# A change to a kernel

A Trainium2 kernel in Tile for eight cores. Each change is traced through the code before it is run; then its result is given, and at the end why.

## The inputs

From the reference program:

~~~python
kernel_name = 'mk_flamingo_gated_d1_seqx_r8_c07e05'
~~~

The reference program's inputs, by name, type and shape, before any split over the cores:

~~~text
x: bfloat16 [16, 56, 128]
ctx_1024: bfloat16 [16, 1500, 128]
g_xattn: bfloat16 [1]
g_ffn: bfloat16 [1]
L0_xattn_Wq: bfloat16 [128, 128]
L0_xattn_bq: bfloat16 [128]
L0_xattn_Wk: bfloat16 [128, 128]
L0_xattn_bk: bfloat16 [128]
L0_xattn_Wv: bfloat16 [128, 128]
L0_xattn_bv: bfloat16 [128]
L0_xattn_Wo: bfloat16 [128, 128]
L0_xattn_bo: bfloat16 [128]
L0_ffn_W1: bfloat16 [8, 128, 512]
L0_ffn_b1: bfloat16 [8, 512]
L0_ffn_W2: bfloat16 [8, 512, 128]
L0_ffn_b2: bfloat16 [8, 128]
L0_ffn_Wr: bfloat16 [128, 8]
L0_ffn_br: bfloat16 [8]
~~~

## The kernel

This version passes the check below.

~~~python
import ml_dtypes
import numpy as np
import concourse.tile as tile
from concourse import mybir
BF = mybir.dt.bfloat16
F32 = mybir.dt.float32
AF = mybir.ActivationFunctionType
ALU = mybir.AluOpType
AX = mybir.AxisListType
L, D, H, DK, E, HID = 56, 128, 16, 8, 8, 512
NB = 2
T = NB * L
EPS = 1e-5
def input_shard_spec():
    return {
        "x": (("core_a", "core_b", "hbm"), None, None),
        "ctx_1024": (("core_a", "core_b", "hbm"), None, None),
    }
def _spectral_rows():
    freq = np.concatenate([np.arange(29), np.arange(1, 28)])
    is_sin = np.arange(56) >= 29
    weight = np.where((freq == 0) | (freq == 28), 1.0, 2.0)
    return freq, is_sin, weight
def _tables():
    freq, is_sin, weight = _spectral_rows()
    n = np.arange(L)
    ang = 2 * np.pi * np.outer(n, freq) / L
    cos, sin = np.cos(ang), np.sin(ang)
    f1 = np.where(is_sin, -sin, cos)
    f2 = np.where(is_sin, cos, sin)
    fwd = np.zeros((128, 2, 128))
    icorr = np.zeros((128, NB, 2, L))
    sfwd = np.zeros((128, 2, 2, 128))
    iout = np.zeros((128, 2, T))
    edc = np.zeros((128, 128))
    for b in range(NB):
        r = slice(64 * b, 64 * b + 56)
        t = slice(L * b, L * b + L)
        fwd[t, 0, r], fwd[t, 1, r] = f1, f2
        icorr[r, b, 0] = (weight * cos).T / (L * DK)
        icorr[r, b, 1] = -(weight * sin).T / (L * DK)
        iout[r, 0, t] = (weight * cos).T / L
        iout[r, 1, t] = -(weight * sin).T / L
        edc[0, 64 * b] = L
        for j in range(2):
            m = min(32, L - 32 * j)
            sfwd[32 * b : 32 * b + m, j, 0, r] = f1[32 * j : 32 * j + m]
            sfwd[32 * b : 32 * b + m, j, 1, r] = f2[32 * j : 32 * j + m]
    eye = np.eye(128)
    cen = eye - 1.0 / 128
    ones = np.zeros((128, T))
    ones[0] = 1.0
    early = fwd.reshape(128, -1)
    late = np.concatenate(
        [
            icorr.reshape(128, -1),
            sfwd.reshape(128, -1),
            iout.reshape(128, -1),
            cen,
            eye,
            edc,
            ones,
        ],
        axis=1,
    )
    return early.astype(ml_dtypes.bfloat16), late.astype(ml_dtypes.bfloat16)
def kernel(tc: tile.TileContext, ins: dict, outs: list) -> None:
    nc = tc.nc
    out = outs[0]
    early_np, late_np = _tables()
    early_d = nc.inline_tensor(early_np, name="dft_early")
    late_d = nc.inline_tensor(late_np, name="dft_late")
    with (
        tc.sbuf_pool(name="w", bufs=1) as wp,
        tc.sbuf_pool(name="work", bufs=1) as sp,
        tc.psum_pool(name="ps", bufs=1) as pp,
    ):
        x = wp.tile([T, D], BF, name="x")
        ctx = wp.tile([T, D], BF, name="ctx")
        fwd = wp.tile([128, 2, 128], BF, name="fwd")
        late = wp.tile([128, late_np.shape[1]], BF, name="late")
        wq = wp.tile([128, D], BF, name="wq")
        wk = wp.tile([128, D], BF, name="wk")
        wv = wp.tile([128, D], BF, name="wv")
        wob = wp.tile([128, 2, D], BF, name="wob")
        wr = wp.tile([128, E], BF, name="wr")
        rows = wp.tile([128, 3, D], BF, name="rows")
        brow = wp.tile([128, E], BF, name="brow")
        b2row = wp.tile([128, E, D], BF, name="b2row")
        b1 = wp.tile([128, HID], BF, name="b1")
        gts = wp.tile([128, 2], BF, name="gts")
        w1 = wp.tile([128, E, HID], BF, name="w1")
        w2 = wp.tile([128, E, 4, D], BF, name="w2")
        negh = wp.tile([T, 1], F32, name="negh")
        nc.sync.dma_start(out=x[:], in_=ins["x"][:].rearrange("b l d -> (b l) d"))
        for b in range(NB):
            nc.scalar.dma_start(out=ctx[L * b : L * b + L, :], in_=ins["ctx_1024"][b, 0:L, :])
        nc.sync.dma_start(out=fwd[:], in_=early_d[:].rearrange("p (s r) -> p s r", s=2))
        nc.sync.dma_start(out=wk[:], in_=ins["L0_xattn_Wk"][:, :])
        nc.scalar.dma_start(out=wq[:], in_=ins["L0_xattn_Wq"][:, :])
        nc.sync.dma_start(out=late[:], in_=late_d[:, :])
        nc.sync.dma_start(out=wv[:], in_=ins["L0_xattn_Wv"][:, :])
        nc.sync.dma_start(out=wob[:, 0, :], in_=ins["L0_xattn_Wo"][:, :])
        w1v = ins["L0_ffn_W1"][:].rearrange("e d h -> d e h")
        w2v = ins["L0_ffn_W2"][:].rearrange("e (p c) d -> p e c d", c=4)
        for e0 in range(0, E, 4):
            nc.sync.dma_start(out=w1[:, e0 : e0 + 4, :], in_=w1v[:, e0 : e0 + 4, :])
            nc.sync.dma_start(out=w2[:, e0 : e0 + 4], in_=w2v[:, e0 : e0 + 4])
        nc.gpsimd.memset(negh[:], -0.5)
        nc.gpsimd.memset(rows[:], 0.0)
        nc.gpsimd.memset(wob[:, 1, :], 0.0)
        nc.gpsimd.memset(b1[:], 0.0)
        nc.gpsimd.memset(brow[:], 0.0)
        nc.gpsimd.memset(b2row[:], 0.0)
        for i, n in enumerate(("L0_xattn_bq", "L0_xattn_bk", "L0_xattn_bv")):
            nc.gpsimd.dma_start(out=rows[0:1, i, :], in_=ins[n][:].unsqueeze(0))
        nc.gpsimd.dma_start(out=wob[0:1, 1, :], in_=ins["L0_xattn_bo"][:].unsqueeze(0))
        nc.gpsimd.dma_start(out=b1[0:E, :], in_=ins["L0_ffn_b1"][:, :])
        nc.gpsimd.dma_start(out=gts[:, 0:1], in_=ins["g_xattn"][:].unsqueeze(0).to_broadcast([128, 1]))
        nc.gpsimd.dma_start(out=gts[:, 1:2], in_=ins["g_ffn"][:].unsqueeze(0).to_broadcast([128, 1]))
        nc.gpsimd.dma_start(out=wr[:], in_=ins["L0_ffn_Wr"][:, :])
        nc.gpsimd.dma_start(out=brow[0:1, :], in_=ins["L0_ffn_br"][:].unsqueeze(0))
        nc.gpsimd.dma_start(out=b2row[0:1], in_=ins["L0_ffn_b2"][:].unsqueeze(0))
        o = 0
        def cut(width):
            nonlocal o
            o += width
            return late[:, o - width : o]
        icorr = cut(NB * 2 * L).rearrange("p (b c t) -> p b c t", b=NB, c=2)
        sfwd = cut(512).rearrange("p (j s r) -> p j s r", j=2, s=2)
        iout = cut(2 * T).rearrange("p (c t) -> p c t", c=2)
        cen_eye = late[:, o : o + 256]
        cut(128)
        eye = cut(128)
        edc = cut(128)
        ones = cut(T)
        def bank(tag, shape, dtype=F32, bufs=1):
            return pp.tile(shape, dtype, name=tag, tag=tag, bufs=bufs)
        st = sp.tile([T, 6], F32, name="st")
        mv = sp.tile([T, 2], F32, name="mv")
        ve = sp.tile([T, 1], F32, name="ve")
        rstd = sp.tile([T, 1], F32, name="rstd")
        xn = sp.tile([T, D], BF, name="xn")
        nc.vector.bn_stats(out=st[:], in_=x[:])
        nc.vector.bn_aggr(out=mv[:], in_=st[:])
        nc.vector.tensor_scalar(out=ve[:], in0=mv[:, 1:2], scalar1=EPS, scalar2=None, op0=ALU.add)
        nc.gpsimd.tensor_tensor(out=rstd[:], in0=ve[:], in1=negh[:], op=ALU.pow)
        nc.vector.tensor_scalar(
            out=xn[:], in0=x[:], scalar1=mv[:, 0:1], scalar2=rstd[:], op0=ALU.subtract, op1=ALU.mult
        )
        tg = sp.tile([128, 2], F32, name="tg")
        nc.scalar.activation(tg[:], gts[:], AF.Tanh)
        zk_p = bank("h", [128, 256], bufs=4)
        nc.tensor.matmul(zk_p[:], ctx[:], fwd[0:T].rearrange("p s r -> p (s r)"), start=True, stop=True)
        zk = sp.tile([128, 2, 128], BF, name="zk")
        nc.scalar.copy(zk[:].rearrange("p s r -> p (s r)"), zk_p[:])
        kv_p = bank("h", [128, 3, 128], bufs=4)
        for s in range(2):
            nc.tensor.matmul(kv_p[:, s, :], zk[:, s, :], wk[:], start=s == 0, stop=False)
            if s == 0:
                nc.tensor.matmul(kv_p[:, s, :], edc, rows[:, 1, :], start=False, stop=False)
        nc.tensor.matmul(kv_p[:, 2, :], zk[:, 0, :], wv[:], start=False, stop=False)
        nc.tensor.matmul(kv_p[:, 2, :], edc, rows[:, 2, :], start=False, stop=True)
        kv = sp.tile([128, 3, 128], BF, name="kv")
        nc.scalar.copy(kv[:], kv_p[:])
        zq_p = bank("h", [128, 128], bufs=4)
        nc.tensor.matmul(zq_p[:], xn[:], fwd[0:T, 0, :], start=True, stop=True)
        zq = sp.tile([128, 128], BF, name="zq")
        nc.scalar.copy(zq[:], zq_p[:])
        q_p = bank("h", [128, 128], bufs=4)
        nc.tensor.matmul(q_p[:], zq[:], wq[:], start=True, stop=False)
        nc.tensor.matmul(q_p[:], edc, rows[:, 0, :], start=False, stop=True)
        prod = sp.tile([128, 2, H, DK], F32, name="prod")
        nc.vector.tensor_tensor(
            out=prod[:].rearrange("p c h d -> p c (h d)"),
            in0=q_p[:].unsqueeze(1).to_broadcast([128, 2, 128]),
            in1=kv[:, 0:2, :],
            op=ALU.mult,
        )
        ps = sp.tile([128, 2, 32], BF, name="ps")
        nc.gpsimd.memset(ps[:], 0.0)
        with nc.allow_low_precision(reason="bf16 spectrum"):
            nc.vector.tensor_reduce(out=ps[:, :, 0:H], in_=prod[:], op=ALU.add, axis=AX.X)
        corr = bank("s", [64, L], bufs=2)
        for b in range(NB):
            for c in range(2):
                nc.tensor.matmul(
                    corr[32 * b : 32 * b + 32, :], ps[:, c, :], icorr[:, b, c, :], start=c == 0, stop=c == 1
                )
        nmax = sp.tile([64, 1], F32, name="nmax")
        top = sp.tile([64, 8], F32, name="top")
        ex = sp.tile([64, L], F32, name="ex")
        sm = sp.tile([64, L], F32, name="sm")
        ssum = sp.tile([64, 1], F32, name="ssum")
        srec = sp.tile([64, 1], F32, name="srec")
        sn = sp.tile([64, 64], BF, name="sn")
        st_ = sp.tile([128, 2, 32], BF, name="st_")
        nc.gpsimd.memset(sn[:], 0.0)
        nc.gpsimd.memset(st_[:], 0.0)
        nc.vector.tensor_reduce(out=nmax[:], in_=corr[:], op=ALU.max, axis=AX.X, negate=True)
        nc.vector.max(out=top[:], in_=corr[:])
        nc.scalar.activation(ex[:], corr[:], AF.Exp, bias=nmax[:])
        nc.vector.scalar_tensor_tensor(
            out=sm[:], in0=corr[:], scalar=top[:, 3:4], in1=ex[:], op0=ALU.is_ge, op1=ALU.mult, accum_out=ssum[:]
        )
        nc.vector.reciprocal(srec[:], ssum[:])
        nc.vector.tensor_scalar(out=sn[:, 0:L], in0=sm[:], scalar1=srec[:], scalar2=None, op0=ALU.mult)
        nc.vector.transpose(out=st_[0:64].rearrange("p j h -> p (j h)"), in_=sn[:])
        s_p = bank("s", [128, 2, H], bufs=2)
        for s in range(2):
            for j in range(2):
                nc.tensor.matmul(s_p[:, s, :], sfwd[:, j, s, :], st_[:, j, 0:H], start=s + j == 0, stop=s + j == 2)
        pv = sp.tile([128, 2, H, DK], BF, name="pv")
        for c in range(2):
            nc.vector.tensor_tensor(
                out=pv[:, c],
                in0=s_p[:, c].unsqueeze(2).to_broadcast([128, H, DK]),
                in1=kv[:, 2, :].rearrange("p (h d) -> p h d", h=H),
                op=ALU.mult,
            )
        ot_p = bank("s", [128, T], bufs=2)
        for c in range(2):
            nc.tensor.matmul(
                ot_p[:], pv[:, c].rearrange("p h d -> p (h d)"), iout[:, c, :], start=c == 0, stop=c == 1
            )
        ot = sp.tile([128, T], BF, name="ot")
        nc.scalar.activation(ot[:], ot_p[:], AF.Copy, scale=tg[:, 0:1])
        xt_p = bank("h", [128, T], BF, bufs=4)
        nc.tensor.transpose(xt_p[:], x[:], eye[0:T, 0:T])
        xt = sp.tile([128, T], BF, name="xt")
        nc.scalar.copy(xt[:], xt_p[:])
        wom = sp.tile([128, 2], F32, name="wom")
        nc.vector.tensor_reduce(out=wom[:], in_=wob[:], op=ALU.add, axis=AX.X)
        wcat = sp.tile([128, 2, 2, D], BF, name="wcat")
        for i in range(2):
            nc.vector.scalar_tensor_tensor(
                out=wcat[:, i, 0, :],
                in0=wom[:, i : i + 1].to_broadcast([128, D]),
                scalar=-1.0 / D,
                in1=wob[:, i, :],
                op0=ALU.mult,
                op1=ALU.add,
            )
        nc.gpsimd.tensor_copy(wcat[:, :, 1, :], wob[:])
        tgrow = sp.tile([128, T], BF, name="tgrow")
        nc.gpsimd.tensor_scalar(out=tgrow[:], in0=ones, scalar1=tg[:, 0:1], scalar2=None, op0=ALU.mult)
        x1_p = bank("s", [T, 2, D], bufs=2)
        x1f = x1_p[:].rearrange("p s d -> p (s d)")
        nc.tensor.matmul(x1f, xt[:], cen_eye, start=True, stop=False)
        nc.tensor.matmul(x1f, tgrow[:], wcat[:, 1].rearrange("p s d -> p (s d)"), start=False, stop=False)
        nc.tensor.matmul(x1f, ot[:], wcat[:, 0].rearrange("p s d -> p (s d)"), start=False, stop=True)
        x1c = sp.tile([T, D], F32, name="x1c")
        sq = sp.tile([T, D], F32, name="sq")
        ssq = sp.tile([T, 1], F32, name="ssq")
        v2 = sp.tile([T, 1], F32, name="v2")
        r2 = sp.tile([T, 1], F32, name="r2")
        x2n = sp.tile([T, D], BF, name="x2n")
        nc.scalar.activation(sq[:], x1_p[:, 0, :], AF.Square, accum_out=ssq[:])
        nc.vector.tensor_scalar(out=v2[:], in0=ssq[:], scalar1=1.0 / D, scalar2=EPS, op0=ALU.mult, op1=ALU.add)
        nc.gpsimd.tensor_tensor(out=r2[:], in0=v2[:], in1=negh[:], op=ALU.pow)
        nc.vector.tensor_scalar(out=x2n[:], in0=x1_p[:, 0, :], scalar1=r2[:], scalar2=None, op0=ALU.mult)
        acc = sp.tile([T, D], F32, name="acc")
        nc.scalar.copy(acc[:], x1_p[:, 1, :])
        xt2_p = bank("s", [128, T], BF, bufs=2)
        nc.tensor.transpose(xt2_p[:], x2n[:], eye[0:T, 0:T])
        xt2 = sp.tile([128, T], BF, name="xt2")
        nc.vector.tensor_copy(xt2[:], xt2_p[:])
        h_ps = []
        for e in range(E):
            h_p = bank("h", [128, 4, T], bufs=4)
            for c in range(4):
                nc.tensor.matmul(
                    h_p[:, c, :],
                    b1[:].rearrange("p (q c) -> p c q", c=4)[:, c, :],
                    eye[:, e : e + 1].to_broadcast([128, T]),
                    start=c == 0,
                    stop=False,
                )
            h_ps.append(h_p)
        lg = bank("s", [T, E], bufs=2)
        hs = []
        for e in range(E):
            for c in range(4):
                nc.tensor.matmul(
                    h_ps[e][:, c, :],
                    w1[:, e, :].rearrange("p (q c) -> p c q", c=4)[:, c, :],
                    xt2[:],
                    start=False,
                    stop=c == 3,
                )
            if e == 0:
                nc.tensor.matmul(lg[:], xt2[:], wr[:], start=True, stop=False)
                nc.tensor.matmul(lg[:], ones, brow[:], start=False, stop=True)
            h_s = sp.tile([128, 4, T], BF, name="h_s", bufs=3)
            nc.scalar.activation(h_s[:], h_ps[e][:], AF.Gelu)
            hs.append(h_s)
            if e == 0:
                t2 = sp.tile([T, 8], F32, name="t2")
                nmid = sp.tile([T, 1], F32, name="nmid")
                th = sp.tile([T, E], F32, name="th")
                mk = sp.tile([T, E], F32, name="mk")
                u = sp.tile([T, E], F32, name="u")
                us = sp.tile([T, 1], F32, name="us")
                ur = sp.tile([T, 1], F32, name="ur")
                wt = sp.tile([T, E], F32, name="wt")
                nc.vector.max(out=t2[:], in_=lg[:])
                nc.vector.tensor_scalar(
                    out=nmid[:], in0=t2[:, 0:1], scalar1=t2[:, 1:2], scalar2=-0.5, op0=ALU.add, op1=ALU.mult
                )
                nc.scalar.activation(th[:], lg[:], AF.Tanh, bias=nmid[:])
                nc.vector.tensor_scalar(out=mk[:], in0=lg[:], scalar1=t2[:, 1:2], scalar2=None, op0=ALU.is_ge)
                nc.vector.scalar_tensor_tensor(
                    out=u[:], in0=th[:], scalar=1.0, in1=mk[:], op0=ALU.add, op1=ALU.mult, accum_out=us[:]
                )
                nc.vector.reciprocal(ur[:], us[:])
                nc.vector.tensor_scalar(
                    out=wt[:], in0=u[:], scalar1=ur[:], scalar2=tg[0:T, 1:2], op0=ALU.mult, op1=ALU.mult
                )
        mine = sp.tile([128, D], BF, name="mine")
        nc.gpsimd.memset(mine[:], 0.0)
        for e in range(E):
            o_p = bank("o", [T, D], bufs=2)
            dst = o_p[:]
            nc.tensor.matmul(dst, ones, b2row[:, e, :], start=True, stop=False)
            for c in range(4):
                nc.tensor.matmul(dst, hs[e][:, c, :], w2[:, e, c, :], start=False, stop=c == 3)
            nc.vector.scalar_tensor_tensor(
                out=mine[0:T, :] if e == E - 1 else acc[:],
                in0=dst,
                scalar=wt[:, e : e + 1],
                in1=acc[:],
                op0=ALU.mult,
                op1=ALU.add,
            )
        every = sp.tile([128, 8, D], BF, name="every")
        with tc.collective(replica_groups=[list(range(8))], shared_outs=[every[:]], sems=1) as cc:
            (recv,) = cc.sems
            cc.remote_dma_broadcast_einops(every[:], mine[:], remote_sem=recv, repeat="R p f -> S p R f")
            cc.wait_inc(recv, 16, acquire=[every[:]])
        nc.sync.dma_start(out=out[:].rearrange("(r b) l d -> (b l) r d", r=8), in_=every[0:T])
~~~

## The check

Each version is built for the chip and then run in the instruction-level simulator with its race detector on. The run must end, and the outputs must be finite and agree with the reference within bounds. A version can fail by a data race, a semaphore race, a deadlock, NaN or inf, wrong values, a read of memory that it has not written, or a refusal by the build. The simulator fills memory that was never written with NaN and refuses most reads of bytes that still belong to an earlier tile. Tile gives a tile its slot at its first write; tiles of one tag take their slots in the order in which the code first writes them, while other ready work may be reordered; a deadlock over slots is found when the kernel is built.

## Change 1, to the kernel above

~~~diff
--- before.py
+++ after.py
@@ -2,6 +2,7 @@
 import numpy as np
 import concourse.tile as tile
 from concourse import mybir
+from concourse.libnrt import PhysicalAddress, get_dma_mask_from_physical, logical_to_physical_core_id
 BF = mybir.dt.bfloat16
 F32 = mybir.dt.float32
 AF = mybir.ActivationFunctionType
@@ -106,6 +107,10 @@
         for e0 in range(0, E, 4):
             nc.sync.dma_start(out=w1[:, e0 : e0 + 4, :], in_=w1v[:, e0 : e0 + 4, :])
             nc.sync.dma_start(out=w2[:, e0 : e0 + 4], in_=w2v[:, e0 : e0 + 4])
+        land = nc.dram_tensor("land", [8, T, D], BF)
+        blank = wp.tile([128, 7 * D], BF, name="blank")
+        nc.vector.memset(blank[:], 0.0)
+        nc.sync.dma_start(out=land[:].rearrange("r (q j) d -> (r q) (j d)", j=7), in_=blank[:])
         nc.gpsimd.memset(negh[:], -0.5)
         nc.gpsimd.memset(rows[:], 0.0)
         nc.gpsimd.memset(wob[:, 1, :], 0.0)
@@ -332,9 +337,27 @@
                 op0=ALU.mult,
                 op1=ALU.add,
             )
-        every = sp.tile([128, 8, D], BF, name="every")
-        with tc.collective(replica_groups=[list(range(8))], shared_outs=[every[:]], sems=1) as cc:
+        with tc.collective(replica_groups=[list(range(8))], shared_outs=[land[:]], sems=1) as cc:
             (recv,) = cc.sems
-            cc.remote_dma_broadcast_einops(every[:], mine[:], remote_sem=recv, repeat="R p f -> S p R f")
-            cc.wait_inc(recv, 16, acquire=[every[:]])
-        nc.sync.dma_start(out=out[:].rearrange("(r b) l d -> (b l) r d", r=8), in_=every[0:T])
+            for arm in tc.SwitchCoreId([mybir.EngineType.Pool]):
+                rank = arm.logical % 8
+                base = arm.logical - rank
+                total = 0
+                for r in range(8):
+                    src = logical_to_physical_core_id(base + r, arm.node_id_4)
+                    dst = logical_to_physical_core_id(base, arm.node_id_4)
+                    mask = get_dma_mask_from_physical(src, dst)
+                    total += bin(mask).count("1")
+                    if r == rank:
+                        pa = PhysicalAddress.from_phys(dst, node_id=arm.node_id_4)
+                        cc.remote_dma(
+                            land[rank],
+                            mine[0:T, :],
+                            remote_sem=recv,
+                            dma_engine_mask=mask,
+                            pid=pa.pnc,
+                            routing_id=pa.rid,
+                        )
+                if rank == 0:
+                    cc.wait_inc(recv, total, acquire=[land[:]])
+        nc.sync.dma_start(out=out[:].rearrange("(r b) l d -> r (b l) d", r=8), in_=land[:])
~~~

### Trace

1. Hunks, in order.
- Imports: three helpers for physical addresses and engine masks.
- Setup: DRAM tensor `land` [8, 112, 128] BF, SBUF tile `blank` [128, 896] BF in pool `w`, a Vector memset of it, and a sync-queue DMA that zeroes `land`.
- Tail: the SBUF tile `every` and the broadcast go. A collective over `land` opens, with a Pool switch on core id, one `remote_dma` per core into the base core's `land[rank]`, and a wait on rank 0 only. The output DMA reads `land` with a new rearrange. No PSUM bank or PSUM tag changes.

2. Shapes of the zero fill. In `land[:].rearrange("r (q j) d -> (r q) (j d)", j=7)`, 112 = 16·7, so q = 16, r q = 128 and j d = 896. `blank` is [128, 7·128] = [128, 896], so the shapes agree. The row stride of r is 112·128 = 14336 and that of q is 896; 16·896 = 14336, so r and q merge into one dimension. All 8·112·128 = 114688 elements are written, and 128·896 = 114688. Nothing in `land` is left unwritten.

3. First write of `blank`. `nc.vector.memset(blank[:], 0.0)` covers the whole tile before the DMA that reads it, and Tile tracks that read after write. `blank` takes 1792 bytes per partition in a bufs=1 pool, while `every` gave back 2048. Space does not grow.

4. Neighbours of the added instructions. On the Vector queue the memset waits on nothing and stands ahead of `bn_stats`. On the sync queue the fill follows the `w1` and `w2` loads. Neither depends on anything later, so no cycle starts here.

5. Loop over r, rank 0. `base = 0`, and r runs 0 to 7. At r = 0, `src == dst`, the mask is taken and `total` grows by its popcount; `r == rank` holds, so core 0 sends `mine[0:T, :]` to its own `land[0]`. For r = 1..7 only `total` grows. After the loop `total` is the sum of eight popcounts, and `cc.wait_inc(recv, total, acquire=[land[:]])` is issued.

6. Loop, rank 3. `base = 3 - 3 = 0`. At r = 0, 1, 2 only `total` changes. At r = 3 the mask from `src` to `dst` is computed and the send to `land[3]` is issued with that mask. At r = 4..7 nothing is sent. `rank == 0` is false, so there is no wait. Rank 7 does the same with its send on the last trip.

7. Does the wait count match the increments? Each sender uses the same `mask` expression that rank 0 counts, with the same `base` and the same node id. If a remote DMA raises the remote semaphore once per engine in its mask, the sum is exact. The Trainium skill's DMA page says that each participating engine's last descriptor posts a strongly ordered +1, landing after that engine's data; it states this for the generated DMAs and does not spell out `remote_dma`. The old literal 16 for eight senders fits two engines each. An early pass from partial completions cannot occur, because `recv` is used once and the wait asks for the full sum. The body of `remote_dma` is not printed.

8. Can a sender's `recv` be left uneven on ranks 1 to 7? Every `dst` is `base`, so only core 0's `recv` is raised. The other seven neither receive nor wait. No wait there hangs, and no increment there is unconsumed.

9. Could core 0's zero fill land after a peer's remote write? The fill is a sync DMA on core 0 and the peer's write comes from another core. The link between them is `shared_outs=[land[:]]`: a collective has ready signals that peers wait for, and naming `land` there places the fill, an earlier write of those bytes, before core 0's ready signal. If Tile tracks the raw DRAM tensor as it tracks the DRAM tensors at the other DMAs, the fill is ordered. The internals of `tc.collective` are left out.

10. Are the eight remote writes disjoint? `land[rank]` is [112, 128], 28672 bytes, at offset rank·28672. Ranks 0 to 7 fill the tensor without overlap, so eight concurrent writers do not collide.

11. Source operand. `mine[0:T, :]` is [112, 128] BF, written at e = 7 by `out=mine[0:T, :] if e == E - 1 else acc[:]`. The source and destination shapes are equal and there is no cast. Partitions 112 to 127 are no longer sent, and nothing needs them. Remote DMA into HBM is a recognised form: the Trainium skill's page on hangs counts a remote DMA into HBM among remote writes. Its transpose hazard needs a crossbar DMA transpose. The transposes here run on TensorE and VectorE, which closes that point.

12. Output on core 0. `out` [16, 56, 128] under `"(r b) l d -> r (b l) d"` is [8, 112, 128], the shape of `land`. Row t = 56·b + l of rank r goes to batch 2r + b, position l. The old form sent `every[t, r]` to the same place. The read follows `acquire=[land[:]]`, which makes the wait the producer of `land` for the sync DMA.

13. Output on cores 1 to 7. Their `land` holds only the zero fill, and `out` receives finite zeros. Is this a wrong value? It is if the check compares every core's `out` with the reference; it is not if the result is read from the first core. The printed code has an `input_shard_spec` and no statement about outputs. The zero fill serves exactly these cores, since on core 0 every byte is overwritten; it keeps their outputs finite and their reads of `land` initialised. Which cores are compared is not shown, so this point stays open.

14. Does the Pool switch hold a conflict with work outside it? The Pool instructions before it are memsets, DMAs and the power ops, all ahead of `mine`'s last write. The send follows the final `scalar_tensor_tensor`, and nothing on Pool comes afterwards that the sync DMA awaits except the wait itself. No cycle appears.

15. Weighing. Shapes, bytes, slots and count are consistent, and no fault is certain on the printed lines. The largest open risk is step 13, zeros on seven cores, which would be wrong values. Behind it come a builder refusal of the DRAM destination or of the one-armed wait, then the ordering of the fill. The riskiest new access is core 0's read of `land` after eight remote writes, closed by `cc.wait_inc(recv, total, acquire=[land[:]])`. The forecast is a pass, with moderate confidence.

Verdict before the run: it passes the check (chance of passing: 57 in 100).

### Result

The version passed the check.

## Why change 1 passed

A near version produced NaN or inf:

~~~text
concourse.bass_interp.WorkerFailure: Worker process crashed during simulation: 2 (exit code 1), 3 (exit code 1)
Worker 2 raised bass_rust.NonfiniteError: land has 114688 nan elements, 100%
(The other workers' errors are in this exception's `raised`, and on stderr.)
~~~

From that version to this one:

~~~diff
--- before.py
+++ after.py
@@ -108,4 +108,8 @@
             nc.sync.dma_start(out=w1[:, e0 : e0 + 4, :], in_=w1v[:, e0 : e0 + 4, :])
             nc.sync.dma_start(out=w2[:, e0 : e0 + 4], in_=w2v[:, e0 : e0 + 4])
+        land = nc.dram_tensor("land", [8, T, D], BF)
+        blank = wp.tile([128, 7 * D], BF, name="blank")
+        nc.vector.memset(blank[:], 0.0)
+        nc.sync.dma_start(out=land[:].rearrange("r (q j) d -> (r q) (j d)", j=7), in_=blank[:])
         nc.gpsimd.memset(negh[:], -0.5)
         nc.gpsimd.memset(rows[:], 0.0)
@@ -334,5 +338,4 @@
                 op1=ALU.add,
             )
-        land = nc.dram_tensor("land", [8, T, D], BF)
         with tc.collective(replica_groups=[list(range(8))], shared_outs=[land[:]], sems=1) as cc:
             (recv,) = cc.sems
~~~

Most exposed are the seven cores that receive nothing. Each core sends only to `dst = logical_to_physical_core_id(base, arm.node_id_4)`, so only the base core's `land` gets the rank slices. Yet every core runs `in_=land[:]` in the last DMA.

The near version lacked the fill and stopped with "land has 114688 nan elements, 100%" on worker 2; worker 3 crashed too. 8·112·128 is 114688, the whole tensor. The message names no instruction, but that output DMA is the only one in the printed code that reads `land`. The rule comes from the check: never-written memory is NaN.

Here `nc.vector.memset(blank[:], 0.0)` and the DMA into `land` write all 128·896 = 114688 elements on each core first, so the others store finite zeros. Passing shows that zeros there were tolerated; how the check picks cores is not printed.

On the base core all eight slices replace the zeros. The settled rules order the read: `cc.wait_inc(recv, total, acquire=[land[:]])` only declares a count, and the read after the join waits for the largest declared over the arms, the other arms being padded up to it. `total` sums the same `mask` expression that the senders use. The fill's order before peer writes rests on `shared_outs=[land[:]]`, whose code is not printed; the race detector reported nothing.

On a chip. No chip run of this version is shown, and a pass in the simulator leaves that open.

The trace in hindsight. The forecast was right. Step 13 decided it: the fill keeps the seven other cores' reads initialised. The result closes its doubt about zeros there, and the doubts of steps 7 and 9 in the simulator only.

Step 8 says the other seven "neither receive nor wait"; the output DMA stands after the join, which pads their count to the largest.

Step 14 lists Pool work as "memsets, DMAs and the power ops", but `nc.gpsimd.tensor_copy` and `nc.gpsimd.tensor_scalar` are there too. It also counts "the wait itself" as Pool work; by default `cc.wait_inc` executes nothing.

Steps 7 and 9 rested on left-out bodies of `remote_dma` and `tc.collective`.

To carry over. When a broadcast becomes a gather to one core but every core still reads the landing buffer, check that the cores which receive nothing have written all of it first, and that the declared count sums the masks the senders really use.
